# A change to a kernel

A Trainium2 kernel in raw Bass. Each change is traced through the code before it is run; then its result is given, and at the end why.

## The inputs

From the reference program:

~~~python
kernel_name = 'mk_cond_seq_d2_seqx_r4_d025d2'
~~~

The reference program's inputs, by name, type and shape:

~~~text
x: float32 [32, 256, 256]
itok_B_34_63: int32 [32]
fside_Bx16xSxS_0: float32 [32, 16, 256, 256]
condB_safetyscore: float32 [32]
mask_Bx1xSxS_bk0: bool [32, 1, 256, 256]
L0_cond_W_ada: float32 [256, 512]
L0_cond_b_ada: float32 [512]
L0_cond_Wq: float32 [256, 256]
L0_cond_bq: float32 [256]
L0_cond_Wk: float32 [256, 256]
L0_cond_bk: float32 [256]
L0_cond_Wv: float32 [256, 256]
L0_cond_bv: float32 [256]
L0_cond_Wo: float32 [256, 256]
L0_cond_bo: float32 [256]
L0_cond_W1: float32 [256, 1024]
L0_cond_b1: float32 [1024]
L0_cond_W2: float32 [1024, 256]
L0_cond_b2: float32 [256]
L0_cond_g2: float32 [256]
L0_cond_beta2: float32 [256]
L1_cond_U: float32 [256, 32]
L1_cond_V: float32 [256, 32]
L1_cond_safety_bias: float32 [256]
L1_cond_gate_w1: float32 [64, 256]
L1_cond_gate_b1: float32 [64]
L1_cond_gate_w2: float32 [1, 64]
L1_cond_gate_b2: float32 [1]
L1_cond_resp_w: float32 [256, 32]
L1_cond_resp_b: float32 [256]
~~~

## The kernel

This version passes the check below. Parts that the changes do not touch are left out, as marked.

~~~python
from contextlib import ExitStack
import numpy as np
import concourse.bass as bass
from concourse import mybir
F32 = mybir.dt.float32
BF16 = mybir.dt.bfloat16
I32 = mybir.dt.int32
U8 = mybir.dt.uint8
ALU = mybir.AluOpType
ACT = mybir.ActivationFunctionType
P = 128
B, S, D = 32, 256, 256
H, HD = 16, 16
F = 1024
R = 32
GW = 64
QT = S // P
DC = D // P
FC = F // P
HG = 4
NG = H // HG
CH = 8
RING = 4
VW = 32
LN_EPS = 1e-5
GS_EPS = 1e-8
SPLIT = [(0, 0), (0, 1), (0, 2), (1, 0), (1, 1), (2, 0)]
NS = len(SPLIT)
KQ = NS * HD
GELU_A = 1.702
TWO_PI = 2.0 * np.pi
# ... lines 32 to 34 left out
MASKED = -1.0e30
ROW_MAX_NEG = 1.0e29
MAGIC = 1.5 * 2.0**23
PI_IN = 3.1415925
class Batch:
    def __init__(self, off, i=None):
        self.par = off % 2
        self.half = off // 2 if i is None else i + off // 2
        self.n = off if i is None else 2 * i + off
        self.off, self.i = off, i
    def plus(self, k):
        return Batch(self.off + k, self.i)
def run_batches(eng, first, loop_from, loop_to, last, body):
    for b in range(first, loop_from):
        body(Batch(b), b)
    with eng.Fori(0, (loop_to - loop_from) // 2) as i:
        for off in range(2):
            body(Batch(loop_from + off, i), None)
    for b in range(loop_to, last):
        body(Batch(b), b)
def attention_block_kernel(nc, x, itok, fside, score, mask, W_ada, b_ada, Wq, bq, Wk, bk, Wv, bv, Wo, bo,
                           W1, b1, W2, b2, g2, beta2, U, V, safety_bias, gate_w1T, gate_b1, gate_w2T, gate_b2,
                           resp_wT, resp_b, freqs, out):
    with ExitStack() as ctx:
        def sb(name, shape, dt=F32):
            return ctx.enter_context(nc.sbuf_tensor(name, shape, dt))
        def sem(name):
            return ctx.enter_context(nc.semaphore(name))
        parts_d = nc.dram_tensor("parts_d", (2, 2, 3 * DC, P, S), BF16, kind="Internal").ap()
        x2_d = nc.dram_tensor("x2_d", (B, S, D), F32, kind="Internal").ap()
# ... lines 65 to 69 left out
        ident = sb("ident", [P, P]); later = sb("later", [P, R, R]); expo = sb("expo", [P, 2, 2])
# ... lines 71 to 76 left out
        uv = sb("uv", [P, 2, DC, R]); ucol = sb("ucol", [P, 2, DC]); gsb = sb("gsb", [P, 2, R]); gii = sb("gii", [P, 2])
        nrm = sb("nrm", [P, 2]); nrme = sb("nrme", [P, 2]); rnrm = sb("rnrm", [P, 2]); qneg = sb("qneg", [P, 2, DC]); coef = sb("coef", [P, 2, R])
        respT = sb("respT", [R, D]); gram = sb("gram", [R, R]); t1 = sb("t1", [R, D]); t2 = sb("t2", [R, D]); uoT = sb("uoT", [R, D]); resp_m = sb("resp_m", [P, DC, D])
# ... lines 80 to 110 left out
        pooled = sb("pooled", [P, DC]); h1 = sb("h1", [GW, 1]); gth = sb("gth", [P, 1]); strg = sb("strg", [P, 2])
        st6b = sb("st6b", [P, QT, 6]); mvb = sb("mvb", [P, 2, QT, 2]); vpeb = sb("vpeb", [P, QT]); rstdb = sb("rstdb", [P, QT]); mnegb = sb("mnegb", [P, QT]); nmrb = sb("nmrb", [P, QT])
        bank = [ctx.enter_context(nc.psum_tensor(f"bank{i}", [P, 512], F32)) for i in range(8)]
        def tiles2(i):
            return bank[i][:].rearrange("p (a s) -> p a s", a=2)
        qk_ps = [tiles2(0), tiles2(1)]
        tp_ps = [tiles2(2), tiles2(3)]
        pv_ps = bank[4][:, 0:S]
        prep_a, prep_b, tail_ps = tiles2(5), tiles2(6), tiles2(7)
        s_load = sem("s_load"); s_const = sem("s_const"); s_dve0 = sem("s_dve0"); s_red = sem("s_red"); s_sin = sem("s_sin"); s_emb = sem("s_emb")
        s_act0 = sem("s_act0"); s_adaps = sem("s_adaps"); s_setup = sem("s_setup")
        s_gcol = sem("s_gcol"); s_gram = sem("s_gram"); s_gii = sem("s_gii"); s_gnrm = sem("s_gnrm"); s_gp = sem("s_gp"); s_gself = sem("s_gself")
        s_rm = sem("s_rm"); s_rmc = sem("s_rmc")
        s_x = [sem("s_x0"), sem("s_x1")]; s_mk = [sem("s_mk0"), sem("s_mk1")]; s_bias = [sem(f"s_bias{i}") for i in range(RING)]
        s_wq_d = sem("s_partq_out"); s_wk_d = sem("s_partk_out"); s_stq = [sem("s_stackq0"), sem("s_stackq1")]; s_stk = [sem("s_stackk0"), sem("s_stackk1")]
# ... lines 126 to 153 left out
        def x_view(b):
            return x[bass.ds(b.n, 1)].rearrange("a (t p) d -> p (a t) d", p=P)
        def bias_chunk(b, c, qt):
            return fside[bass.ds(b.n, 1), c * CH:(c + 1) * CH, qt * P:(qt + 1) * P, :].rearrange("a h p k -> p (a h) k")
# ... lines 158 to 163 left out
        def _(sp):
            for dst, src, *own in loads:
                sp.dma_start(dst, src).then_inc(own[0] if own else s_load, 16)
            def load_mask(b):
                sp.dma_start(mk[:, b.par], mask[bass.ds(b.n, 1)].rearrange("a c (t p) k -> p (a c t) k", p=P)).then_inc(s_mk[b.par], 16)
            def load_bias(b, c):
                slot = 2 * b.par + c
                for qt in range(QT):
                    sp.dma_start(ring[:, slot, qt], bias_chunk(b, c, qt)).then_inc(s_bias[slot], 16)
            def restack(b):
                for t, (s_out_d, s_in) in enumerate(((s_wq_d, s_stq), (s_wk_d, s_stk))):
                    sp.wait_ge(s_p3, 2 * b.n + t + 1)
                    sp.dma_start(parts_d[b.par, t].rearrange("a p s -> p a s"),
                                 parts[:, t].rearrange("p a c s -> p (a c) s")).then_inc(s_out_d, 16)
                for t, (s_out_d, s_in) in enumerate(((s_wq_d, s_stq), (s_wk_d, s_stk))):
                    sp.wait_ge(s_out_d, 16 * b.n + 16)
                    for i, pair in enumerate(SPLIT):
                        src = parts_d[b.par, t, DC * pair[t]:DC * pair[t] + DC].rearrange("c (j d) s -> d (c j) s", d=HD)
                        sp.dma_start(stack[HD * i:HD * i + HD, b.par, t], src).then_inc(s_in[b.par], 16)
            load_mask(Batch(0))
            load_mask(Batch(1))
            load_bias(Batch(0), 0)
            load_bias(Batch(0), 1)
            restack(Batch(0))
            load_bias(Batch(1), 0)
            load_bias(Batch(1), 1)
            def store_x2(b):
                sp.wait_ge(s_x2, b.n + 1)
                sp.dma_start(x2_d[bass.ds(b.n, 1)].rearrange("a (t p) d -> p (a t) d", p=P), x2s[:, b.par]).then_inc(s_x2st[b.par], 16)
            def body(b, n):
                if n is None or n + 2 < B:
                    sp.wait_ge(s_xn, b.n + 1)
                    sp.dma_start(xt[:, b.par], x_view(b.plus(2))).then_inc(s_x[b.par], 16)
                    sp.wait_ge(s_maskv, b.n + 1)
                    load_mask(b.plus(2))
                if n is None or n + 1 < B:
                    restack(b.plus(1))
                if n is None or n + 2 < B:
                    sp.wait_ge(s_tp, H * b.n + CH)
                    load_bias(b.plus(2), 0)
                if n is None or n >= 1:
                    store_x2(b.plus(-1))
                if n is None or n + 2 < B:
                    sp.wait_ge(s_tp, H * b.n + H)
                    load_bias(b.plus(2), 1)
            run_batches(sp, 0, 3, B - 3, B, body)
            store_x2(Batch(B - 1))
            def load_y(b):
                sp.wait_ge(s_x2st[b.par], 16 * b.half + 16)
                sp.dma_start(y2[:, b.par], x2_d[bass.ds(b.n, 1)].rearrange("a (t p) d -> p (a t) d", p=P)).then_inc(s_y[b.par], 16)
            def store_out(b):
                sp.wait_ge(s2_fin, b.n + 1)
                sp.dma_start(out[bass.ds(b.n, 1)].rearrange("a (t p) d -> p (a t) d", p=P), fin[:, b.par]).then_inc(s_out[b.par], 16)
            sp.wait_ge(s_tp, H * B)
            load_y(Batch(0))
            load_y(Batch(1))
            def body2(b, n):
                if n is None or n + 2 < B:
                    sp.wait_ge(s2_yn, b.n + 1)
                    sp.wait_ge(s2_yb, b.n + 1)
                    load_y(b.plus(2))
                if n is None or n >= 1:
# ... lines 226 to 228 left out
            for par in range(2):
                sp.wait_ge(s_out[par], 16 * B // 2)
        @block.gpsimd
        def _(pool):
# ... lines 233 to 235 left out
            nc.gpsimd.memset(expo[:, 1], 0.5).then_inc(s_gp, 1)
            pool.wait_ge(s_gp, 1)
            nc.gpsimd.affine_select(out=ident[:], in_=ident[:], compare_op=ALU.not_equal, fill=1.0, base=0,
                                    pattern=[[-1, P]], channel_multiplier=1)
            nc.gpsimd.affine_select(out=later[:], in_=later[:], compare_op=ALU.is_gt, fill=0.0, base=0,
                                    pattern=[[-1, R], [1, R]], channel_multiplier=0).then_inc(s_const, 1)
            pool.wait_ge(s_const, 1)
            def gs_norm(i):
                pool.wait_ge(s_gii, i + 1)
                nc.gpsimd.tensor_tensor(nrm[:], gii[:], expo[:, 1], ALU.pow).then_inc(s_gp, 1)
                pool.wait_ge(s_gp, i + 2)
                pool.nop(nofuse=True)
                nc.gpsimd.tensor_scalar(nrme[:], nrm[:], GS_EPS, 1.0, ALU.add, ALU.mult).then_inc(s_gnrm, 1)
            with pool.Fori(0, R) as i:
                gs_norm(i)
            def inv_std(b):
                pool.wait_ge(s_stats, b.n + 1)
                pool.nop(nofuse=True)
                nc.gpsimd.tensor_scalar(vpe[:], mv[:, :, 1], LN_EPS, 1.0, ALU.add, ALU.mult)
                nc.gpsimd.tensor_scalar(mneg[:], mv[:, :, 0], -1.0, 1.0, ALU.mult, ALU.mult).then_inc(s_pool, 1)
                pool.wait_ge(s_pool, 2 * b.n + 1)
                if b.i is not None or b.off >= 1:
                    pool.wait_ge(s_xn, b.n)
                nc.gpsimd.tensor_tensor(rstd[:], vpe[:], expo[:, 0], ALU.pow).then_inc(s_pool, 1)
                pool.wait_ge(s_pool, 2 * b.n + 2)
                nc.gpsimd.tensor_tensor(nmr[:], mneg[:], rstd[:], ALU.mult).then_inc(s_rstd, 1)
            def mask_values(b):
                pool.wait_ge(s_mk[b.par], 16 * b.half + 16)
                if b.i is not None or b.off >= 1:
                    pool.wait_ge(s_masked, 2 * NG * b.n)
                pool.nop(nofuse=True)
                nc.gpsimd.tensor_scalar(maskv[:], mk[:, b.par], MASKED, 1.0, ALU.mult, ALU.mult).then_inc(s_maskv, 1)
                pool.wait_ge(s_maskv, b.n + 1)
            def add_mask(b, g):
                slot, h0 = 2 * b.par + g // 2, (g % 2) * HG
                if g % 2 == 0:
                    pool.wait_ge(s_bias[slot], 32 * b.half + 32)
                for qt in range(QT):
                    v = ring[:, slot, qt, h0:h0 + HG]
                    m = maskv[:, qt:qt + 1].to_broadcast([P, HG, S])
                    nc.gpsimd.tensor_tensor(v, v, m, ALU.add).then_inc(s_masked, 1)
            inv_std(Batch(0))
            inv_std(Batch(1))
            def body(b, n):
                mask_values(b)
                add_mask(b, 0)
                add_mask(b, 1)
                if n is None or 1 <= n < B - 1:
                    inv_std(b.plus(1))
                add_mask(b, 2)
                add_mask(b, 3)
            run_batches(pool, 0, 3, B - 3, B, body)
            def inv_std2(b):
                pool.wait_ge(s2_stats, b.n + 1)
                if b.i is not None or b.off >= 1:
                    pool.wait_ge(s2_rstd, b.n)
                pool.nop(nofuse=True)
                nc.gpsimd.tensor_scalar(vpeb[:], mvb[:, b.par, :, 1], LN_EPS, 1.0, ALU.add, ALU.mult)
                nc.gpsimd.tensor_scalar(mnegb[:], mvb[:, b.par, :, 0], -1.0, 1.0, ALU.mult, ALU.mult).then_inc(s2_pool, 1)
                pool.wait_ge(s2_pool, 2 * b.n + 1)
                if b.i is not None or b.off >= 1:
                    pool.wait_ge(s2_yn, b.n)
                nc.gpsimd.tensor_tensor(rstdb[:], vpeb[:], expo[:, 0], ALU.pow).then_inc(s2_pool, 1)
                pool.wait_ge(s2_pool, 2 * b.n + 2)
                nc.gpsimd.tensor_tensor(nmrb[:], mnegb[:], rstdb[:], ALU.mult).then_inc(s2_rstd, 1)
                if b.i is not None or b.off >= 2:
                    pool.wait_ge(s2_hid, b.n - 1)
                nc.gpsimd.tensor_tensor(yb[:, b.par], y2[:, b.par], b2b[:].unsqueeze(1).to_broadcast([P, QT, D]), ALU.add).then_inc(s2_yb, 1)
            run_batches(pool, 0, 4, B, B, lambda b, n: inv_std2(b))
        @block.vector
        def _(dve):
            chain = [0]
            def link(ins):
                chain[0] += 1
                ins.then_inc(s_dve0, 1)
                dve.wait_ge(s_dve0, chain[0])
# ... lines 312 to 314 left out
            def stats(b):
                dve.wait_ge(s_x[b.par], 16 * b.half + 16)
                if b.i is not None or b.off >= 1:
                    dve.wait_ge(s_rstd, b.n)
                for t in range(QT):
                    ins = nc.vector.bn_stats(st6[:, t], xt[:, b.par, t])
                ins.then_inc(s_stats6, 1)
                dve.wait_ge(s_stats6, b.n + 1)
                dve.nop(nofuse=True)
                for t in range(QT):
                    ins = nc.vector.bn_aggr(mv[:, t], st6[:, t])
                ins.then_inc(s_stats, 1)
            stats(Batch(0))
            dve.wait_ge(s_load, 16 * n_loads)
            nc.vector.tensor_scalar(wq[:], wq[:], HD ** -0.5, None, ALU.mult)
            nc.vector.tensor_scalar(bqk[:, 0], bqk[:, 0], HD ** -0.5, None, ALU.mult)
            nc.vector.tensor_scalar(w2[:], w2[:], 0.5, None, ALU.mult)
            nc.vector.tensor_scalar(b1t[:], b1c[:], 0.5 * GELU_A, None, ALU.mult)
            nc.vector.tensor_scalar(gb2h[:], gb2[:], 0.5, None, ALU.mult)
            nc.vector.tensor_tensor(cb[:], cb[:], cb2[:], ALU.add)
# ... lines 335 to 348 left out
            nc.vector.tensor_scalar(modh[:], modt[:], 0.25, 0.25, ALU.mult, ALU.add)
            dve.wait_ge(s_adaps, 1)
            for c in range(DC):
                nc.vector.tensor_scalar(adaS[:, c], bank[7][:, c * B:(c + 1) * B], bada[:, c:c + 1], 1.0, ALU.add, ALU.add)
            for c in range(DC):
                link(nc.vector.tensor_scalar(adaB[:, c], bank[7][:, (DC + c) * B:(DC + c + 1) * B], bada[:, DC + c:DC + c + 1], None, ALU.add))
            dve.wait_ge(s_const, 1)
            with dve.Fori(0, R) as i:
                def column():
                    return uv[:, :, :, bass.ds(i, 1)].rearrange("p a c r -> p a (c r)")
                nc.vector.tensor_copy(ucol[:], column()).then_inc(s_gcol, 1)
                dve.wait_ge(s_gram, i + 1)
                nc.vector.tensor_copy(gsb[:], bank[0][:, 0:2 * R].rearrange("p (a r) -> p a r", a=2)).then_inc(s_gself, 1)
                dve.wait_ge(s_gself, 5 * i + 1)
                nc.vector.tensor_copy(gii[:], gsb[:, :, bass.ds(i, 1)].rearrange("p a r -> p (a r)")).then_inc(s_gii, 1)
                dve.wait_ge(s_gnrm, i + 1)
                nc.vector.reciprocal(rnrm[:], nrme[:]).then_inc(s_gself, 1)
                dve.wait_ge(s_gself, 5 * i + 2)
                for a in range(2):
                    nc.vector.scalar_tensor_tensor(coef[:, a], gsb[:, a], rnrm[:, a:a + 1],
                                                   later[:, bass.ds(i, 1)].rearrange("p a r -> p (a r)"), ALU.mult, ALU.mult)
                    ins = nc.vector.tensor_scalar(qneg[:, a], ucol[:, a], rnrm[:, a:a + 1], -1.0, ALU.mult, ALU.mult)
                ins.then_inc(s_gself, 1)
                dve.wait_ge(s_gself, 5 * i + 3)
                for a in range(2):
                    for c in range(DC):
                        ins = nc.vector.scalar_tensor_tensor(uv[:, a, c], coef[:, a], qneg[:, a, c:c + 1], uv[:, a, c], ALU.mult, ALU.add)
                ins.then_inc(s_gself, 1)
                dve.wait_ge(s_gself, 5 * i + 4)
                nc.vector.tensor_scalar(column(), qneg[:], -1.0, None, ALU.mult).then_inc(s_gself, 1)
                dve.wait_ge(s_gself, 5 * i + 5)
            dve.wait_ge(s_rm, 1)
            nc.vector.tensor_copy(gram[:], bank[1][0:R, 0:R])
            nc.vector.tensor_copy(t1[:], bank[2][0:R, 0:D])
            nc.vector.tensor_copy(uoT[:], bank[3][0:R, 0:D]).then_inc(s_rmc, 1)
            dve.wait_ge(s_rm, 2)
            nc.vector.tensor_copy(t2[:], bank[4][0:R, 0:D]).then_inc(s_rmc, 1)
            dve.wait_ge(s_rm, 3)
            nc.vector.tensor_copy(resp_m[:], tiles2(5)).then_inc(s_setup, 1)
            dve.wait_ge(s_setup, 1)
            stats(Batch(1))
            def reduce_head(b, h):
                slot = 2 * b.par + h // CH
                dve.wait_ge(s_qk, H * b.n + h + 1)
                for qt in range(QT):
                    v = ring[:, slot, qt, h % CH]
                    if h % HG == 0:
                        dve.wait_ge(s_masked, 2 * NG * b.n + 2 * (h // HG) + qt + 1)
                    dve.nop(nofuse=True)
                    nc.vector.tensor_tensor_reduce(out=v, in0=qk_ps[h % 2][:, qt], in1=v, scale=-1.0, scalar=ROW_MAX_NEG,
                                                   op0=ALU.add, op1=ALU.min, accum_out=nmax[:, b.par, h, qt:qt + 1]).then_inc(s_reduced, 1)
            def copy_pT(b, h):
                dve.wait_ge(s_tp, H * b.n + h + 1)
                free_pT(dve, b, h)
                nc.vector.tensor_copy(pT[:, h % (2 * HG)], tp_ps[h % 2]).then_inc(s_ptd, 1)
            def xT_out(b):
                dve.wait_ge(s_xtp, b.n + 1)
                for c in range(DC):
                    ins = nc.vector.tensor_scalar(xT[:, c], prep_a[:, c], adaS[:, c, bass.ds(b.n, 1)], adaB[:, c, bass.ds(b.n, 1)], ALU.mult, ALU.add)
                ins.then_inc(s_xT, 1)
            def rest1(b, t):
                ps = prep_b if t == 0 else prep_a
                dve.wait_ge(s_p1, 2 * b.n + t + 1)
                for c in range(DC):
                    ins = nc.vector.scalar_tensor_tensor(ps[:, c], ps[:, c], bqk[:, t, c:c + 1], parts[:, t, 0, c], ALU.add, ALU.subtract)
                ins.then_inc(s_r1, 1)
            def rest2(b, t):
                ps = prep_b if t == 0 else prep_a
                dve.wait_ge(s_p2, 2 * b.n + t + 1)
                nc.vector.tensor_tensor(parts[:, t, 2], ps, parts[:, t, 1], ALU.subtract).then_inc(s_p3, 1)
            def v_out(b):
                dve.wait_ge(s_vp, b.n + 1)
                for t in range(QT):
                    ins = nc.vector.tensor_tensor(vt[:, b.par, t, :, 0:HD], prep_b[:, t].rearrange("p (h d) -> p h d", d=HD),
                                                  bvb[:].rearrange("p (h d) -> p h d", d=HD), ALU.add)
                ins.then_inc(s_v, 1)
            def xres_out(b):
                dve.wait_ge(s_xb, b.n + 1)
                if b.i is not None or b.off >= 2:
                    dve.wait_ge(s_x2, b.n - 1)
                nc.vector.tensor_tensor(xres[:, b.par], prep_a, bob[:].unsqueeze(1).to_broadcast([P, QT, D]), ALU.add).then_inc(s_xres, 1)
            def normalise_ctx(b, qt):
                dve.wait_ge(s_cn, 2 * b.n + qt + 1)
                heads = bank[7][:].rearrange("p (h w) -> p h w", w=VW)
                nc.vector.reciprocal(rec[:, qt].unsqueeze(2), heads[:, :, HD:HD + 1]).then_inc(s_rec, 1)
                dve.wait_ge(s_rec, 2 * b.n + qt + 1)
                nc.vector.tensor_tensor(ctxn[:, qt].rearrange("p (h d) -> p h d", d=HD), heads[:, :, 0:HD],
                                        rec[:, qt].unsqueeze(2).to_broadcast([P, H, HD]), ALU.mult).then_inc(s_ctxn, 1)
            def x2_out(b):
                dve.wait_ge(s_o, b.n + 1)
                if b.i is not None or b.off >= 2:
                    dve.wait_ge(s_x2st[b.par], 16 * b.half)
                dve.wait_ge(s_xres, b.n + 1)
                nc.vector.tensor_tensor(x2s[:, b.par], tail_ps, xres[:, b.par], ALU.add).then_inc(s_x2, 1)
            def prep_all(b):
                xT_out(b)
                rest1(b, 0)
                rest2(b, 0)
                rest1(b, 1)
                rest2(b, 1)
                v_out(b)
                xres_out(b)
            prep_all(Batch(0))
            def body(b, n):
                prep = n is None or n + 1 < B
                tail = n is None or n >= 1
                for h in range(H):
                    reduce_head(b, h)
                    if h == 1 and tail:
                        copy_pT(b.plus(-1), H - 1)
                    elif h % 2 == 1 and h > 1:
                        copy_pT(b, h - 2)
                    if prep:
                        if h == 1:
                            xT_out(b.plus(1))
                        if h == 4:
                            rest1(b.plus(1), 0)
                        if h == 6:
                            rest2(b.plus(1), 0)
                            rest1(b.plus(1), 1)
                        if h == 7:
                            rest2(b.plus(1), 1)
                        if h == 10:
                            v_out(b.plus(1))
                    if h == 3 and (n is None or n + 2 < B):
                        stats(b.plus(2))
                    if tail:
                        if h == 5:
                            normalise_ctx(b.plus(-1), 0)
                        if h == 8:
                            normalise_ctx(b.plus(-1), 1)
                        if h == 12:
                            x2_out(b.plus(-1))
                    if prep and h == 13:
                        xres_out(b.plus(1))
            run_batches(dve, 0, 3, B - 3, B, body)
            last = Batch(B - 1)
            copy_pT(last, H - 1)
            normalise_ctx(last, 0)
            normalise_ctx(last, 1)
            x2_out(last)
            def stats2(b):
                dve.wait_ge(s_y[b.par], 16 * b.half + 16)
                if b.i is not None or b.off >= 1:
                    dve.wait_ge(s2_stats, b.n)
                for t in range(QT):
                    ins = nc.vector.bn_stats(st6b[:, t], y2[:, b.par, t])
                ins.then_inc(s2_six, 1)
                dve.wait_ge(s2_six, b.n + 1)
                if b.i is not None or b.off >= 2:
                    dve.wait_ge(s2_rstd, b.n - 1)
                dve.nop(nofuse=True)
                dve.nop(nofuse=True)
                for t in range(QT):
                    ins = nc.vector.bn_aggr(mvb[:, b.par, t], st6b[:, t])
                ins.then_inc(s2_stats, 1)
# ... lines 505 to 553 left out
        def _(act):
# ... lines 555 to 559 left out
            def xn_out(b):
                act.wait_ge(s_rstd, b.n + 1)
                act.wait_ge(s_x[b.par], 16 * b.half + 16)
                if b.i is not None or b.off >= 1:
                    act.wait_ge(s_xtp, b.n)
                for t in range(QT):
                    ins = nc.scalar.activation(xn[:, t], xt[:, b.par, t], ACT.Identity, bias=nmr[:, t:t + 1], scale=rstd[:, t:t + 1])
                ins.then_inc(s_xn, 1)
            def exp_head(b, h):
                slot = 2 * b.par + h // CH
                for qt in range(QT):
                    v = ring[:, slot, qt, h % CH]
                    act.wait_ge(s_reduced, 2 * H * b.n + 2 * h + qt + 1)
                    nc.scalar.activation(v, v, ACT.Exp, bias=nmax[:, b.par, h, qt:qt + 1], scale=-1.0).then_inc(s_exp, 1)
            def copy_pT(b, h):
                act.wait_ge(s_tp, H * b.n + h + 1)
                free_pT(act, b, h)
                nc.scalar.activation(pT[:, h % (2 * HG)], tp_ps[h % 2], ACT.Copy).then_inc(s_pta, 1)
            def part1(b, t):
                ps = prep_b if t == 0 else prep_a
                act.wait_ge(s_qp if t == 0 else s_kp, b.n + 1)
                if b.i is not None or b.off >= 1:
                    act.wait_ge(s_wq_d if t == 0 else s_wk_d, 16 * b.n)
                for c in range(DC):
                    ins = nc.scalar.activation(parts[:, t, 0, c], ps[:, c], ACT.Identity, bias=bqk[:, t, c:c + 1])
                ins.then_inc(s_p1, 1)
            def part2(b, t):
                ps = prep_b if t == 0 else prep_a
                act.wait_ge(s_r1, 2 * b.n + t + 1)
                nc.scalar.activation(parts[:, t, 1], ps, ACT.Copy).then_inc(s_p2, 1)
            def pv_out(b, g):
                act.wait_ge(s_pv, NG * b.n + g + 1)
                if g == 0 and (b.i is not None or b.off >= 1):
                    act.wait_ge(s_cn, 2 * b.n)
                nc.scalar.activation(pv_sb[:, g], pv_ps, ACT.Copy).then_inc(s_pvc, 1)
            def ctxT_out(b):
                act.wait_ge(s_cT, b.n + 1)
                nc.scalar.activation(ctxT[:], tail_ps, ACT.Copy).then_inc(s_ctxT, 1)
            def prep_parts(b):
                for t in range(2):
                    part1(b, t)
                    part2(b, t)
            act.wait_ge(s_setup, 1)
            xn_out(Batch(0))
            prep_parts(Batch(0))
            xn_out(Batch(1))
            def body(b, n):
                prep = n is None or n + 1 < B
                tail = n is None or n >= 1
                for h in range(H):
                    exp_head(b, h)
                    if h % 2 == 1:
                        copy_pT(b, h - 1)
                    if h == 2 and tail:
                        pv_out(b.plus(-1), NG - 1)
                    if h in (6, 10, 14):
                        pv_out(b, h // HG - 1)
                    if prep:
                        if h == 3:
                            part1(b.plus(1), 0)
                        if h == 4:
                            part1(b.plus(1), 1)
                        if h == 5:
                            part2(b.plus(1), 0)
                        if h == 7:
                            part2(b.plus(1), 1)
                    if tail and h == 9:
                        ctxT_out(b.plus(-1))
                if n is None or n + 2 < B:
                    xn_out(b.plus(2))
            run_batches(act, 0, 3, B - 3, B, body)
            last = Batch(B - 1)
            pv_out(last, NG - 1)
            ctxT_out(last)
            def yn_out(b):
                act.wait_ge(s2_rstd, b.n + 1)
                act.wait_ge(s_y[b.par], 16 * b.half + 16)
                if b.i is not None or b.off >= 1:
                    act.wait_ge(s2_yt, b.n)
                for t in range(QT):
                    ins = nc.scalar.activation(yn[:, t], y2[:, b.par, t], ACT.Identity, bias=nmrb[:, t:t + 1], scale=rstdb[:, t:t + 1])
                ins.then_inc(s2_yn, 1)
# ... lines 642 to 663 left out
            def gate1(b):
                act.wait_ge(s2_h1p, b.n + 1)
                nc.scalar.activation(h1[:], bank[6][0:GW, 0:1], ACT.Relu, bias=gb1[:], scale=1.0 / S).then_inc(s2_h1, 1)
# ... lines 667 to 694 left out
        def _(pe):
            mm = nc.tensor.matmul
            pe.wait_ge(s_emb, 1)
            for n in range(2 * DC):
                for c in range(2):
                    ins = mm(bank[7][:, n * B:(n + 1) * B], wada[:, c, n * P:(n + 1) * P], emb[:, c], start=(c == 0), stop=(c == 1))
            ins.then_inc(s_adaps, 1)
            with pe.Fori(0, R) as i:
                pe.wait_ge(s_gcol, i + 1)
                for a in range(2):
                    for c in range(DC):
                        ins = mm(bank[0][:, a * R:(a + 1) * R], ucol[:, a, c:c + 1].to_broadcast([P, P]), uv[:, a, c], start=(c == 0), stop=(c == DC - 1))
                ins.then_inc(s_gram, 1)
            pe.wait_ge(s_gself, 5 * R)
            for c in range(DC):
                mm(bank[1][0:R, 0:R], uv[:, 1, c], uv[:, 1, c], start=(c == 0), stop=(c == DC - 1))
            mm(bank[2][0:R, 0:D], uv[0:R, 0, 0], respT[:], start=True, stop=True)
            for c in range(DC):
                ins = nc.tensor.transpose(bank[3][0:R, c * P:(c + 1) * P], uv[:, 0, c], ident[:])
            ins.then_inc(s_rm, 1)
            pe.wait_ge(s_rmc, 1)
            mm(bank[4][0:R, 0:D], gram[:], t1[:], start=True, stop=True).then_inc(s_rm, 1)
            pe.wait_ge(s_rmc, 2)
            for c in range(DC):
                ins = mm(bank[5][:, c * D:(c + 1) * D], uoT[:, c * P:(c + 1) * P], t2[:], start=True, stop=True)
            ins.then_inc(s_rm, 1)
            pe.wait_ge(s_setup, 1)
            def scores(b, h):
                if b.i is not None or H * b.off + h >= 2:
                    pe.wait_ge(s_reduced, 2 * (H * b.n + h - 1))
                if h == 0:
                    pe.wait_ge(s_stq[b.par], 16 * NS * (b.half + 1))
                    pe.wait_ge(s_stk[b.par], 16 * NS * (b.half + 1))
                for qt in range(QT):
                    ins = mm(qk_ps[h % 2][:, qt], stack[:, b.par, 0, h, qt * P:(qt + 1) * P], stack[:, b.par, 1, h, :], start=True, stop=True)
                ins.then_inc(s_qk, 1)
            def transposes(b, h):
                slot = 2 * b.par + h // CH
                if b.i is not None or H * b.off + h >= 2:
                    pe.wait_ge(s_pta if h % 2 == 0 else s_ptd, (H // 2) * b.n + h // 2)
                for qt in range(QT):
                    pe.wait_ge(s_exp, 2 * H * b.n + 2 * h + qt + 1)
                    for kt in range(QT):
                        ins = nc.tensor.transpose(tp_ps[h % 2][:, kt, qt * P:(qt + 1) * P], ring[:, slot, qt, h % CH, kt * P:(kt + 1) * P], ident[:])
                ins.then_inc(s_tp, 1)
            def pv(b, g):
                pe.wait_ge(s_pta, (H // 2) * b.n + 2 * g + 2)
                pe.wait_ge(s_ptd, (H // 2) * b.n + 2 * g + 2)
                if g == 0:
                    pe.wait_ge(s_v, b.n + 1)
                if b.i is not None or NG * b.off + g >= 1:
                    pe.wait_ge(s_pvc, NG * b.n + g)
                for kt in range(QT):
                    for j in range(HG):
                        h = HG * g + j
                        ins = mm(pv_ps[VW * j:VW * (j + 1), :], vt[:, b.par, kt, h], pT[:, h % (2 * HG), kt], start=(kt == 0), stop=(kt == QT - 1))
                ins.then_inc(s_pv, 1)
            def x_transpose(b):
                pe.wait_ge(s_xn, b.n + 1)
                if b.i is not None or b.off >= 1:
                    pe.wait_ge(s_xres, b.n)
                for c in range(DC):
                    for t in range(QT):
                        ins = nc.tensor.transpose(prep_a[:, c, t * P:(t + 1) * P], xn[:, t, c * P:(c + 1) * P], ident[:])
                ins.then_inc(s_xtp, 1)
            def project_qk(b, t):
# ... lines 761 to 764 left out
                for n in range(DC):
                    for c in range(DC):
                        ins = mm(ps[:, n], w[:, c, n * P:(n + 1) * P], xT[:, c], start=(c == 0), stop=(c == DC - 1))
                ins.then_inc(s_qp if t == 0 else s_kp, 1)
            def project_v(b):
                pe.wait_ge(s_p3, 2 * b.n + 1)
                for t in range(QT):
                    for c in range(DC):
                        ins = mm(prep_b[:, t], xT[:, c, t * P:(t + 1) * P], wv[:, c], start=(c == 0), stop=(c == DC - 1))
                ins.then_inc(s_vp, 1)
            def x_back(b):
                pe.wait_ge(s_p3, 2 * b.n + 2)
                for t in range(QT):
                    for c in range(DC):
                        ins = nc.tensor.transpose(prep_a[:, t, c * P:(c + 1) * P], xT[:, c, t * P:(t + 1) * P], ident[:])
                ins.then_inc(s_xb, 1)
            def ctx_natural(b, qt):
                pe.wait_ge(s_pvc, NG * b.n + NG)
                if qt == 0:
                    if b.i is not None or b.off >= 1:
                        pe.wait_ge(s_x2, b.n)
                else:
                    pe.wait_ge(s_ctxn, 2 * b.n + 1)
                for g in range(NG):
                    ins = nc.tensor.transpose(bank[7][:, g * P:(g + 1) * P], pv_sb[:, g, qt * P:(qt + 1) * P], ident[:])
                ins.then_inc(s_cn, 1)
            def ctx_transpose(b):
                pe.wait_ge(s_ctxn, 2 * b.n + 2)
                for c in range(DC):
                    for t in range(QT):
                        ins = nc.tensor.transpose(tail_ps[:, c, t * P:(t + 1) * P], ctxn[:, t, c * P:(c + 1) * P], ident[:])
                ins.then_inc(s_cT, 1)
            def project_o(b):
                pe.wait_ge(s_ctxT, b.n + 1)
                for t in range(QT):
                    for c in range(DC):
                        ins = mm(tail_ps[:, t], ctxT[:, c, t * P:(t + 1) * P], wo[:, c], start=(c == 0), stop=(c == DC - 1))
                ins.then_inc(s_o, 1)
            first = Batch(0)
            x_transpose(first)
            project_qk(first, 0)
            project_qk(first, 1)
            project_v(first)
            x_back(first)
            scores(first, 0)
            scores(first, 1)
            def body(b, n):
                prep = n is None or n + 1 < B
                tail = n is None or n >= 1
                for h in range(H):
                    if h + 2 < H:
                        scores(b, h + 2)
                    elif prep:
                        scores(b.plus(1), h + 2 - H)
                    transposes(b, h)
                    if h == 1 and tail:
                        pv(b.plus(-1), NG - 1)
                    if h in (5, 9, 13):
                        pv(b, h // HG - 1)
                    if prep:
                        if h == 0:
                            x_transpose(b.plus(1))
                        if h == 2:
                            project_qk(b.plus(1), 0)
                        if h == 3:
                            project_qk(b.plus(1), 1)
                        if h == 8:
                            project_v(b.plus(1))
                        if h == 10:
                            x_back(b.plus(1))
                    if tail:
                        if h == 4:
                            ctx_natural(b.plus(-1), 0)
                        if h == 6:
                            ctx_natural(b.plus(-1), 1)
                        if h == 8:
                            ctx_transpose(b.plus(-1))
                        if h == 11:
                            project_o(b.plus(-1))
            run_batches(pe, 0, 3, B - 3, B, body)
            last = Batch(B - 1)
            pv(last, NG - 1)
            ctx_natural(last, 0)
            ctx_natural(last, 1)
            ctx_transpose(last)
            project_o(last)
            pe.wait_ge(s_x2, B)
            def y_transpose(b):
                pe.wait_ge(s2_yn, b.n + 1)
                if b.i is not None or b.off >= 1:
                    pe.wait_ge(s2_hT, b.n)
                for c in range(DC):
                    for t in range(QT):
                        ins = nc.tensor.transpose(tiles2(5)[:, c, t * P:(t + 1) * P], yn[:, t, c * P:(c + 1) * P], ident[:])
                ins.then_inc(s2_yt, 1)
# ... lines 860 to 923 left out
_NAMES = ['W_ada', 'b_ada', 'Wq', 'bq', 'Wk', 'bk', 'Wv', 'bv', 'Wo', 'bo', 'W1', 'b1', 'W2', 'b2', 'g2', 'beta2']
def kernel(**inputs):
# ... lines 926 to 942 left out
    for name, v in feeds.items():
        v = np.ascontiguousarray(v)
        arrays["in_" + name] = v
        aps[name] = nc.dram_tensor("in_" + name, v.shape, mybir.dt.from_np(v.dtype), kind="ExternalInput").ap()
    aps["out"] = nc.dram_tensor("out_0", (B, S, D), F32, kind="ExternalOutput").ap()
# ... lines 948 to 951 left out
~~~

## The check

Each version is built for the chip and then run in the instruction-level simulator with its race detector on. The run must end, and the outputs must be finite and agree with the reference within bounds. A version can fail by a data race, a semaphore race, a deadlock, NaN or inf, wrong values, a read of memory that it has not written, or a refusal by the build. The simulator fills memory that was never written with NaN and refuses most reads of bytes that still belong to an earlier tile. The race detector takes semaphore waits and drains, with what follows from them, as order. Queue order serves between TensorE's matmuls and transposes, except in the row-tile case below; on another engine it does not order a compute instruction's write after an earlier compute instruction's read, whatever the distance. It also counts as data races, when nothing orders them, two engines on one PSUM bank and 32-partition quadrant, reads included; two matmuls from different row tiles of one tiling mode into one bank and quadrant; and two Pool instructions in which different Q7 cores both read or both write the same 16 partitions, the cores being counted from each operand's start partition. A wait on an engine's compute instruction covers its earlier compute instructions. Most reads of SBUF or PSUM bytes last written under another tensor's name are refused, padding included.

## Change 1, to the kernel above

~~~diff
--- before.py
+++ after.py
@@ -44,6 +44,10 @@
         self.off, self.i = off, i
     def plus(self, k):
         return Batch(self.off + k, self.i)
+def behind(b, n, h, k):
+    if h >= k:
+        return (b, h - k) if n is None or n < B else None
+    return (b.plus(-1), h - k + H) if n is None or n >= 1 else None
 def run_batches(eng, first, loop_from, loop_to, last, body):
     for b in range(first, loop_from):
         body(Batch(b), b)
@@ -116,6 +120,7 @@
         qk_ps = [tiles2(0), tiles2(1)]
         tp_ps = [tiles2(2), tiles2(3)]
         pv_ps = bank[4][:, 0:S]
+        gs_ps = bank[4][:, S:S + 2 * R]
         prep_a, prep_b, tail_ps = tiles2(5), tiles2(6), tiles2(7)
         s_load = sem("s_load"); s_const = sem("s_const"); s_dve0 = sem("s_dve0"); s_red = sem("s_red"); s_sin = sem("s_sin"); s_emb = sem("s_emb")
         s_act0 = sem("s_act0"); s_adaps = sem("s_adaps"); s_setup = sem("s_setup")
@@ -186,7 +191,6 @@
             load_bias(Batch(0), 1)
             restack(Batch(0))
             load_bias(Batch(1), 0)
-            load_bias(Batch(1), 1)
             def store_x2(b):
                 sp.wait_ge(s_x2, b.n + 1)
                 sp.dma_start(x2_d[bass.ds(b.n, 1)].rearrange("a (t p) d -> p (a t) d", p=P), x2s[:, b.par]).then_inc(s_x2st[b.par], 16)
@@ -194,6 +198,11 @@
                 if n is None or n + 2 < B:
                     sp.wait_ge(s_xn, b.n + 1)
                     sp.dma_start(xt[:, b.par], x_view(b.plus(2))).then_inc(s_x[b.par], 16)
+                if n is None or n + 1 < B:
+                    if n is None or n >= 1:
+                        sp.wait_ge(s_tp, H * b.n)
+                    load_bias(b.plus(1), 1)
+                if n is None or n + 2 < B:
                     sp.wait_ge(s_maskv, b.n + 1)
                     load_mask(b.plus(2))
                 if n is None or n + 1 < B:
@@ -203,9 +212,6 @@
                     load_bias(b.plus(2), 0)
                 if n is None or n >= 1:
                     store_x2(b.plus(-1))
-                if n is None or n + 2 < B:
-                    sp.wait_ge(s_tp, H * b.n + H)
-                    load_bias(b.plus(2), 1)
             run_batches(sp, 0, 3, B - 3, B, body)
             store_x2(Batch(B - 1))
             def load_y(b):
@@ -246,8 +252,6 @@
                 pool.wait_ge(s_gp, i + 2)
                 pool.nop(nofuse=True)
                 nc.gpsimd.tensor_scalar(nrme[:], nrm[:], GS_EPS, 1.0, ALU.add, ALU.mult).then_inc(s_gnrm, 1)
-            with pool.Fori(0, R) as i:
-                gs_norm(i)
             def inv_std(b):
                 pool.wait_ge(s_stats, b.n + 1)
                 pool.nop(nofuse=True)
@@ -280,9 +284,10 @@
                 mask_values(b)
                 add_mask(b, 0)
                 add_mask(b, 1)
-                if n is None or 1 <= n < B - 1:
-                    inv_std(b.plus(1))
+                if n is None or n + 2 < B:
+                    inv_std(b.plus(2))
                 add_mask(b, 2)
+                gs_norm(b.n)
                 add_mask(b, 3)
             run_batches(pool, 0, 3, B - 3, B, body)
             def inv_std2(b):
@@ -325,6 +330,7 @@
                     ins = nc.vector.bn_aggr(mv[:, t], st6[:, t])
                 ins.then_inc(s_stats, 1)
             stats(Batch(0))
+            dve.wait_ge(s_const, 1)
             dve.wait_ge(s_load, 16 * n_loads)
             nc.vector.tensor_scalar(wq[:], wq[:], HD ** -0.5, None, ALU.mult)
             nc.vector.tensor_scalar(bqk[:, 0], bqk[:, 0], HD ** -0.5, None, ALU.mult)
@@ -352,15 +358,20 @@
                 nc.vector.tensor_scalar(adaS[:, c], bank[7][:, c * B:(c + 1) * B], bada[:, c:c + 1], 1.0, ALU.add, ALU.add)
             for c in range(DC):
                 link(nc.vector.tensor_scalar(adaB[:, c], bank[7][:, (DC + c) * B:(DC + c + 1) * B], bada[:, DC + c:DC + c + 1], None, ALU.add))
-            dve.wait_ge(s_const, 1)
-            with dve.Fori(0, R) as i:
-                def column():
-                    return uv[:, :, :, bass.ds(i, 1)].rearrange("p a c r -> p a (c r)")
-                nc.vector.tensor_copy(ucol[:], column()).then_inc(s_gcol, 1)
+            link(nc.vector.memset(gii[:], 0.0))
+            nc.vector.memset(pooled[:], 0.0).then_inc(s_setup, 1)
+            def column(i):
+                return uv[:, :, :, bass.ds(i, 1)].rearrange("p a c r -> p a (c r)")
+            def gs_column(i, first):
+                if not first:
+                    dve.wait_ge(s_gself, 5 * i)
+                nc.vector.tensor_copy(ucol[:], column(i)).then_inc(s_gcol, 1)
+            def gs_products(i):
                 dve.wait_ge(s_gram, i + 1)
-                nc.vector.tensor_copy(gsb[:], bank[0][:, 0:2 * R].rearrange("p (a r) -> p a r", a=2)).then_inc(s_gself, 1)
+                nc.vector.tensor_copy(gsb[:], gs_ps.rearrange("p (a r) -> p a r", a=2)).then_inc(s_gself, 1)
                 dve.wait_ge(s_gself, 5 * i + 1)
                 nc.vector.tensor_copy(gii[:], gsb[:, :, bass.ds(i, 1)].rearrange("p a r -> p (a r)")).then_inc(s_gii, 1)
+            def gs_update(i):
                 dve.wait_ge(s_gnrm, i + 1)
                 nc.vector.reciprocal(rnrm[:], nrme[:]).then_inc(s_gself, 1)
                 dve.wait_ge(s_gself, 5 * i + 2)
@@ -375,17 +386,16 @@
                         ins = nc.vector.scalar_tensor_tensor(uv[:, a, c], coef[:, a], qneg[:, a, c:c + 1], uv[:, a, c], ALU.mult, ALU.add)
                 ins.then_inc(s_gself, 1)
                 dve.wait_ge(s_gself, 5 * i + 4)
-                nc.vector.tensor_scalar(column(), qneg[:], -1.0, None, ALU.mult).then_inc(s_gself, 1)
-                dve.wait_ge(s_gself, 5 * i + 5)
-            dve.wait_ge(s_rm, 1)
-            nc.vector.tensor_copy(gram[:], bank[1][0:R, 0:R])
-            nc.vector.tensor_copy(t1[:], bank[2][0:R, 0:D])
-            nc.vector.tensor_copy(uoT[:], bank[3][0:R, 0:D]).then_inc(s_rmc, 1)
-            dve.wait_ge(s_rm, 2)
-            nc.vector.tensor_copy(t2[:], bank[4][0:R, 0:D]).then_inc(s_rmc, 1)
-            dve.wait_ge(s_rm, 3)
-            nc.vector.tensor_copy(resp_m[:], tiles2(5)).then_inc(s_setup, 1)
-            dve.wait_ge(s_setup, 1)
+                nc.vector.tensor_scalar(column(i), qneg[:], -1.0, None, ALU.mult).then_inc(s_gself, 1)
+            def response_matrix():
+                dve.wait_ge(s_rm, 1)
+                nc.vector.tensor_copy(gram[:], bank[0][0:R, 0:R])
+                nc.vector.tensor_copy(t1[:], bank[1][0:R, 0:D])
+                nc.vector.tensor_copy(uoT[:], bank[2][0:R, 0:D]).then_inc(s_rmc, 1)
+                dve.wait_ge(s_rm, 2)
+                nc.vector.tensor_copy(t2[:], bank[3][0:R, 0:D]).then_inc(s_rmc, 1)
+                dve.wait_ge(s_rm, 3)
+                nc.vector.tensor_copy(resp_m[:], tiles2(7)).then_inc(s_rmc, 1)
             stats(Batch(1))
             def reduce_head(b, h):
                 slot = 2 * b.par + h // CH
@@ -450,43 +460,49 @@
                 xres_out(b)
             prep_all(Batch(0))
             def body(b, n):
+                main = n is None or n < B
                 prep = n is None or n + 1 < B
                 tail = n is None or n >= 1
                 for h in range(H):
-                    reduce_head(b, h)
-                    if h == 1 and tail:
-                        copy_pT(b.plus(-1), H - 1)
-                    elif h % 2 == 1 and h > 1:
-                        copy_pT(b, h - 2)
+                    if main:
+                        reduce_head(b, h)
+                    at = behind(b, n, h, 3)
+                    if at and at[1] % 2 == 1:
+                        copy_pT(*at)
                     if prep:
                         if h == 1:
                             xT_out(b.plus(1))
                         if h == 4:
                             rest1(b.plus(1), 0)
+                        if h == 5:
+                            rest1(b.plus(1), 1)
                         if h == 6:
                             rest2(b.plus(1), 0)
-                            rest1(b.plus(1), 1)
                         if h == 7:
                             rest2(b.plus(1), 1)
-                        if h == 10:
+                        if h == 9:
                             v_out(b.plus(1))
                     if h == 3 and (n is None or n + 2 < B):
                         stats(b.plus(2))
+                    if main:
+                        if h == 2:
+                            gs_column(b.n, n == 0)
+                        if h == 5:
+                            gs_products(b.n)
+                        if h == 14:
+                            gs_update(b.n)
                     if tail:
-                        if h == 5:
+                        if h == 7:
                             normalise_ctx(b.plus(-1), 0)
-                        if h == 8:
+                        if h == 9:
                             normalise_ctx(b.plus(-1), 1)
                         if h == 12:
                             x2_out(b.plus(-1))
                     if prep and h == 13:
                         xres_out(b.plus(1))
-            run_batches(dve, 0, 3, B - 3, B, body)
+            run_batches(dve, 0, 3, B - 3, B + 1, body)
             last = Batch(B - 1)
-            copy_pT(last, H - 1)
-            normalise_ctx(last, 0)
-            normalise_ctx(last, 1)
-            x2_out(last)
+            response_matrix()
             def stats2(b):
                 dve.wait_ge(s_y[b.par], 16 * b.half + 16)
                 if b.i is not None or b.off >= 1:
@@ -607,13 +623,15 @@
                 prep = n is None or n + 1 < B
                 tail = n is None or n >= 1
                 for h in range(H):
-                    exp_head(b, h)
-                    if h % 2 == 1:
-                        copy_pT(b, h - 1)
-                    if h == 2 and tail:
-                        pv_out(b.plus(-1), NG - 1)
-                    if h in (6, 10, 14):
-                        pv_out(b, h // HG - 1)
+                    at = behind(b, n, h, 1)
+                    if at:
+                        exp_head(*at)
+                    at = behind(b, n, h, 3)
+                    if at and at[1] % 2 == 0:
+                        copy_pT(*at)
+                    at = behind(b, n, h, 8)
+                    if at and at[1] % HG == 0:
+                        pv_out(at[0], at[1] // HG)
                     if prep:
                         if h == 3:
                             part1(b.plus(1), 0)
@@ -621,16 +639,14 @@
                             part1(b.plus(1), 1)
                         if h == 5:
                             part2(b.plus(1), 0)
-                        if h == 7:
+                        if h == 6:
                             part2(b.plus(1), 1)
-                    if tail and h == 9:
+                    if tail and h == 10:
                         ctxT_out(b.plus(-1))
-                if n is None or n + 2 < B:
-                    xn_out(b.plus(2))
-            run_batches(act, 0, 3, B - 3, B, body)
+                    if h == 14 and (n is None or n + 2 < B):
+                        xn_out(b.plus(2))
+            run_batches(act, 0, 3, B - 3, B + 1, body)
             last = Batch(B - 1)
-            pv_out(last, NG - 1)
-            ctxT_out(last)
             def yn_out(b):
                 act.wait_ge(s2_rstd, b.n + 1)
                 act.wait_ge(s_y[b.par], 16 * b.half + 16)
@@ -699,25 +715,29 @@
                 for c in range(2):
                     ins = mm(bank[7][:, n * B:(n + 1) * B], wada[:, c, n * P:(n + 1) * P], emb[:, c], start=(c == 0), stop=(c == 1))
             ins.then_inc(s_adaps, 1)
-            with pe.Fori(0, R) as i:
+            def gs_gram(i, first):
                 pe.wait_ge(s_gcol, i + 1)
+                if not first:
+                    pe.wait_ge(s_gself, 5 * i)
                 for a in range(2):
                     for c in range(DC):
-                        ins = mm(bank[0][:, a * R:(a + 1) * R], ucol[:, a, c:c + 1].to_broadcast([P, P]), uv[:, a, c], start=(c == 0), stop=(c == DC - 1))
+                        ins = mm(gs_ps[:, a * R:(a + 1) * R], ucol[:, a, c:c + 1].to_broadcast([P, P]), uv[:, a, c], start=(c == 0), stop=(c == DC - 1))
                 ins.then_inc(s_gram, 1)
-            pe.wait_ge(s_gself, 5 * R)
-            for c in range(DC):
-                mm(bank[1][0:R, 0:R], uv[:, 1, c], uv[:, 1, c], start=(c == 0), stop=(c == DC - 1))
-            mm(bank[2][0:R, 0:D], uv[0:R, 0, 0], respT[:], start=True, stop=True)
-            for c in range(DC):
-                ins = nc.tensor.transpose(bank[3][0:R, c * P:(c + 1) * P], uv[:, 0, c], ident[:])
-            ins.then_inc(s_rm, 1)
-            pe.wait_ge(s_rmc, 1)
-            mm(bank[4][0:R, 0:D], gram[:], t1[:], start=True, stop=True).then_inc(s_rm, 1)
-            pe.wait_ge(s_rmc, 2)
-            for c in range(DC):
-                ins = mm(bank[5][:, c * D:(c + 1) * D], uoT[:, c * P:(c + 1) * P], t2[:], start=True, stop=True)
-            ins.then_inc(s_rm, 1)
+            def response_matrix():
+                pe.wait_ge(s_gself, 5 * R)
+                for c in range(DC):
+                    mm(bank[0][0:R, 0:R], uv[:, 1, c], uv[:, 1, c], start=(c == 0), stop=(c == DC - 1))
+                mm(bank[1][0:R, 0:D], uv[0:R, 0, 0], respT[:], start=True, stop=True)
+                for c in range(DC):
+                    ins = nc.tensor.transpose(bank[2][0:R, c * P:(c + 1) * P], uv[:, 0, c], ident[:])
+                ins.then_inc(s_rm, 1)
+                pe.wait_ge(s_rmc, 1)
+                mm(bank[3][0:R, 0:D], gram[:], t1[:], start=True, stop=True).then_inc(s_rm, 1)
+                pe.wait_ge(s_rmc, 2)
+                for c in range(DC):
+                    ins = mm(bank[7][:, c * D:(c + 1) * D], uoT[:, c * P:(c + 1) * P], t2[:], start=True, stop=True)
+                ins.then_inc(s_rm, 1)
+                pe.wait_ge(s_rmc, 3)
             pe.wait_ge(s_setup, 1)
             def scores(b, h):
                 if b.i is not None or H * b.off + h >= 2:
@@ -807,20 +827,21 @@
             project_v(first)
             x_back(first)
             scores(first, 0)
-            scores(first, 1)
             def body(b, n):
+                main = n is None or n < B
                 prep = n is None or n + 1 < B
                 tail = n is None or n >= 1
                 for h in range(H):
-                    if h + 2 < H:
-                        scores(b, h + 2)
+                    if main and h + 1 < H:
+                        scores(b, h + 1)
                     elif prep:
-                        scores(b.plus(1), h + 2 - H)
-                    transposes(b, h)
-                    if h == 1 and tail:
-                        pv(b.plus(-1), NG - 1)
-                    if h in (5, 9, 13):
-                        pv(b, h // HG - 1)
+                        scores(b.plus(1), 0)
+                    at = behind(b, n, h, 2)
+                    if at:
+                        transposes(*at)
+                    at = behind(b, n, h, 7)
+                    if at and at[1] % HG == 0:
+                        pv(at[0], at[1] // HG)
                     if prep:
                         if h == 0:
                             x_transpose(b.plus(1))
@@ -832,23 +853,21 @@
                             project_v(b.plus(1))
                         if h == 10:
                             x_back(b.plus(1))
+                    if main and h == 4:
+                        gs_gram(b.n, n == 0)
                     if tail:
-                        if h == 4:
+                        if h == 6:
                             ctx_natural(b.plus(-1), 0)
-                        if h == 6:
+                        if h == 8:
                             ctx_natural(b.plus(-1), 1)
-                        if h == 8:
+                        if h == 9:
                             ctx_transpose(b.plus(-1))
                         if h == 11:
                             project_o(b.plus(-1))
-            run_batches(pe, 0, 3, B - 3, B, body)
+            run_batches(pe, 0, 3, B - 3, B + 1, body)
             last = Batch(B - 1)
-            pv(last, NG - 1)
-            ctx_natural(last, 0)
-            ctx_natural(last, 1)
-            ctx_transpose(last)
-            project_o(last)
             pe.wait_ge(s_x2, B)
+            response_matrix()
             def y_transpose(b):
                 pe.wait_ge(s2_yn, b.n + 1)
                 if b.i is not None or b.off >= 1:
~~~

### Trace

1. The hunks in order.
- `behind` maps (b, h, k) to the head k slots earlier. `gs_ps` is bank 4, columns 256 to 319; `pv_ps` is bank 4, columns 0 to 255.
- SP: the chunk-1 bias load moves from b+2 to b+1, behind `s_tp` at 16b.
- Pool: the `gs_norm` loop becomes one step per batch, and `inv_std(b.plus(2))` replaces b+1.
- DVE: the Gram-Schmidt loop is split into `gs_column`, `gs_products` and `gs_update` at h = 2, 5 and 14. `gii` and `pooled` get memsets, and `s_setup` is now raised there. `response_matrix` moves after the batches. `rest1`, `v_out` and `normalise_ctx` move slots.
- ACT: `exp_head` is one head behind, `copy_pT` three, `pv_out` eight; `part2`, `ctxT_out` and `xn_out` move.
- PE: `gs_gram` at h = 4, `scores` one ahead, `transposes` two behind, `pv` seven behind; the response products use banks 0 to 3 and 7. The DVE, ACT and PE batch loops run to B + 1.

2. `behind` at the ends. At n = 0, h = 1, k = 2 the result is None, so no transpose is issued. At n = 0, h = 2 it is head 0. At n = 32, h = 1 it is head 15 of batch 31, and at h = 2 it is None. In the loop n is None, and Batch(3 + off, i) has plus(-1). Trips cover batches 3 to 28, 26 batches in 13 pairs; batches 29 to 32 are unrolled. `scores(b.plus(1), 0)` runs only at h = 15 for n below 31; at n = 32 both `main` and `prep` are false. Indices close.

3. SP: can the moved bias load stall? In body b it waits `s_tp` at 16b, which PE reaches in its body b at h = 1 (`transposes` of head 15 of b-1). PE at h = 0 and 1 needs scores of b, whose stack was restacked in SP body b-1. Slot 2·par+1 of b+1 was last used by b-1, and all its transposes are covered by that count. `restack(b+1)` follows and is first needed by PE at h = 15. Batch 0 skips the wait, and slot 3 is then unused. No cycle.

4. Pool: `inv_std(b+2)` waits `s_stats` at b+3 from DVE h = 3, which needs heads 0 to 3 and so only `add_mask(b, 0)`, already done. It waits `s_xn` at b+2, from `xn_out(b+1)` in ACT body b-1 at h = 14. `gs_norm(b.n)` waits `s_gii` at b+1 from DVE h = 5, before DVE needs `add_mask(b, 3)` at h = 12. `s_gp` starts at 1 and rises by one per step, so waiting i + 2 matches. Closes.

5. Gram-Schmidt counts. For i = 0, DVE raises `s_gself` to 1 (gsb), 2 (rnrm), 3 (qneg), 4 (uv), 5 (column). Batch 1 waits 5·1 in `gs_column` before reading `uv`; batch 31 ends at 160 = 5R, which the PE `response_matrix` waits for. `gs_gram` waits `s_gcol` at i + 1, raised at DVE h = 2, needing only scores up to head 2, which PE issues at h = 1. No cycle.

6. Pass-1 progress at a middle trip. DVE `rest1(b+1, 1)` at h = 5 waits ACT `part1` at h = 4; ACT `part2(·, 1)` at h = 6 waits that; DVE `rest2(·, 1)` at h = 7 waits `part2`. PE `project_v` at h = 8 waits the h = 6 `rest2`. `normalise_ctx(b-1, 0)` at DVE h = 7 waits PE h = 6; `ctx_transpose` at PE h = 9 waits DVE h = 9, whose head 9 was scored at PE h = 8. `ctxT_out` at ACT h = 10 feeds `project_o` at PE h = 11, then `x2_out` at DVE h = 12. All move forward. `free_pT` and the waits of `project_qk` are left out.

7. Bank 4 is now shared by PE, ACT and DVE. Does the DVE read of `gs_ps` meet the next PE `pv`? `pv(b, 0)` sits at PE h = 7 and waits `s_ptd` at 8b + 2, the DVE copy of head 3 at h = 6, which comes after `gs_products` at h = 5. That increment covers the earlier gsb copy, so this pair is ordered.

8. Does the DVE read at h = 5 overlap the ACT `pv_out(b-1, 3)`? ACT issues that at h = 4, since behind 8 gives head 12, g = 3. On DVE, `rest1(b+1, 1)` precedes `gs_products` at h = 5 and waits `s_p1` at 2(b+1) + 2. That comes from `part1(b+1, 1)`, issued on ACT at h = 4 after `pv_out`. So for batches with `prep` this read is ordered.

9. Does the PE write of `gs_gram` overlap that same ACT read? Take b = 1. PE at h = 3 issues `pv(0, 3)`, which raises `s_pv` to 4. ACT may then run `pv_out(0, 3)`, reading `pv_ps` on all 128 partitions. At h = 4 PE issues:
- `scores(1, 5)`, waiting `s_reduced` at 2·(16 + 4) = 40: heads 0 to 3 of batch 1 reduced;
- `transposes(1, 2)`, waiting `s_pta` at 9 (head 0 copied, ACT h = 3) and `s_exp` up to 32 + 4 + 2 = 38 (head 2, ACT h = 3);
- `gs_gram(1, False)`, waiting `s_gcol` at 2 and `s_gself` at 5.

ACT runs `pv_out(0, 3)` at h = 4, after exp of head 3, so none of those counts covers it. `s_gcol` comes from DVE h = 2 and `s_gself` from the batch-0 update.

10. Could another PE wait imply it? `pv(0, 3)` waits for `s_pvc` only at 3. The wait for `s_pvc` at 4 is in `ctx_natural(b-1, 0)` at h = 6, after `gs_gram`. DVE work needed by scores at h = 4 goes up to `reduce_head(1, 3)`, before its `rest1` at h = 4. The left-out `project_qk` waits belong to h = 2 and 3 and produce the data that ACT's `part1` consumes; the K projection cannot wait on ACT's h = 4 `part1`, which depends on it. No printed line orders the pair.

11. The columns are disjoint, but the Trainium skill's PSUM page states that two engines on one bank and quadrant collide whatever the columns, and that the hardware does not arbitrate. The check counts this as a data race. It recurs for b = 1 to 31; batch 0 has no earlier `pv_out`.

12. The remaining places. `response_matrix` on PE follows `s_x2` at B, after all pass-1 PSUM reads on DVE; its banks 0 to 3 and 7 are read by DVE behind `s_rm`, and PE then waits `s_rmc` at 3 before pass 2. `resp_m` is written before PE continues. `gii` and `pooled` are zeroed in SBUF, legal for the Vector engine. Operand shapes in `gs_ps` are the old 64 columns.

13. Ranking: one fault stands, the unordered PE write of `gs_gram(b)` in bank 4 against ACT's `pv_out(b-1, 3)` read, first possible in batch 1. Nothing earlier deadlocks or reads unwritten bytes on the printed lines. The forecast is a data race by PSUM bank conflict.

Verdict before the run: it fails with a data race (chance of passing: 7 in 100).

### Result

The version failed with a data race.

~~~text
PsumBankConflict: PSUM bank conflict (core 0): Activation READ(bank4) and the earlier PE WRITE(bank4) both use PSUM bank 4, partitions 0-31, and nothing orders them: the earlier instruction is PE instruction #218 and engine Activation is only synchronized with PE instructions through #206.
Prior Instruction I-4890 :  PE Matmult out=[dt.float32@bank4_set+256:[[512, 128], [1, 32]]] in=[dt.float32@uv_set+32:[[128, 128], [1, 32]], dt.float32@ucol_set+1:[[4, 128], [0, 128]]] start_tensor_calc=False stop_tensor_calc=True tile_size=(128, 128) tile_position=(0, 0) 
Current Instruction I-3206 : ACT Activation wait:S[s_pv]>=4 out=[dt.float32@pv_sb_set+768:[[1024, 128], [1, 256]]] in=[dt.float32@bank4_set:[[512, 128], [1, 256]], 0, 1, 0] func=ActivationFunctionType.Copy  update:S[s_pvc]++1
~~~

## Trying a fix

Step 9 found this fault: Activation I-3206, `pv_out` waiting `s_pv` at 4 and reading bank 4, meets PE I-4890, the `gs_gram` matmul at `bank4_set+256`, PE #218, while Activation knows PE only through #206. `gs_gram` must wait until `s_pvc` counts the previous batch's fourth copy.

~~~diff
--- before.py
+++ after.py
@@ -720,4 +720,5 @@
                 if not first:
                     pe.wait_ge(s_gself, 5 * i)
+                    pe.wait_ge(s_pvc, NG * i)
                 for a in range(2):
                     for c in range(DC):
~~~

`s_pvc` at 4b puts the ACT read before `gs_gram(b)`, and through `s_gram` before the DVE read, which also covers batch 31 without `prep`. ACT reaches that copy at h = 4 with scores of head 3 and `pv(b-1, 3)`, both issued by PE h = 3, so no cycle shows. Batch 0 needs no wait. The main risk is a second fault in the reordered schedule or in left-out lines such as `free_pT`. Chance of passing: 82 in 100.

The patched version passed the check.

The run confirms that ordering `gs_gram` behind `s_pvc` at `NG * i` is enough for this check; it was not run on a chip. This is a cure: the `gs_products` read, behind `s_gram`, is ordered too. It gives up the overlap of `gs_gram`, and of the PE work behind it, with ACT's copy of group 3 of the previous batch; the scores and transposes that PE issues earlier at h = 4 may still overlap that copy. The risk named for `free_pT` did not show. No other printed place needs the same mend.

## Why change 1 failed

The deciding rule is that accesses by two engines to one bank and quadrant can collide when nothing orders them, disjoint columns included; it comes from the check and the Trainium skill's PSUM page. Before the change the products ran in bank 0 during setup, ahead of any `pv`, so bank place and program phase kept them apart. The page measured `PSUM_COLLISION` and wrong data on overlap, so a chip would be exposed too (not run).

The trace in hindsight. No step changes the verdict. Step 5 is too narrow in "needing only scores up to head 2": before `gs_column`, DVE also runs `xT_out` at h = 1 and `copy_pT` of head 15 of b-1 at h = 2, whose printed waits are met by PE at h = 0 and h = 1, so its finding of no cycle holds. Steps 9 and 10 decided it and hold.

Steps 6 and 10 left the waits of `project_qk` unseen; the result shows that they do not order this pair. The waits of `free_pT` stay unseen.

Step 8 closed the DVE read only "for batches with `prep`". Batch 31 has no `rest1`, so its `gs_products` against `pv_out(30, 3)` stays open in the failing version (not run). In the patched version `gs_gram(31)` waits for that copy, and the DVE read waits for `gs_gram`.

To carry over. When a new matmul output is put in the spare columns of a PSUM bank already in use, check every other engine's reads and writes of that bank in the same quadrants, columns aside: an earlier one needs a wait in front of the matmul that covers it, and a later one needs a wait that covers the matmul.
